# A change to a kernel

A Trainium2 kernel in raw Bass. Each change is traced through the code before it is run; then its result is given, and at the end why.

## The inputs

From the reference program:

~~~python
kernel_name = 'mk_xattn_ffn_d4_seqx_r8_77b4ba'
~~~

The reference program's inputs, by name, type and shape:

~~~text
x: float32 [16, 64, 512]
ctx_4096: float32 [16, 64, 512]
mask_1x1xSxS2_ff0: float32 [1, 1, 64, 64]
L0_xattn_Wq: float32 [64, 64]
L0_xattn_bq: float32 [64]
L0_xattn_Wk: float32 [64, 64]
L0_xattn_bk: float32 [64]
L0_xattn_Wv: float32 [64, 64]
L0_xattn_bv: float32 [64]
L0_xattn_Wo: float32 [64, 64]
L0_xattn_bo: float32 [64]
L0_ffn_A: float32 [8, 16, 512]
L0_ffn_B: float32 [8, 512, 16]
L0_ffn_Wr: float32 [8, 512]
L0_ffn_br: float32 [8]
L1_xattn_Wq: float32 [1536, 512]
L1_xattn_Wk: float32 [384, 512]
L1_xattn_Wv: float32 [384, 512]
L1_xattn_Wo: float32 [512, 1536]
L1_ffn_A: float32 [4, 16, 512]
L1_ffn_B: float32 [4, 512, 16]
L1_ffn_Wr: float32 [4, 512]
L2_xattn_q_proj_w: float32 [4096, 512]
L2_xattn_k_proj_w: float32 [1024, 512]
L2_xattn_v_proj_w: float32 [1024, 512]
L2_xattn_o_proj_w: float32 [512, 4096]
L2_xattn_q_norm_w: float32 [128]
L2_xattn_k_norm_w: float32 [128]
L2_ffn_W_base: float32 [512, 512]
L2_ffn_b_base: float32 [512]
L2_ffn_W_router: float32 [8, 512]
L2_ffn_b_router: float32 [8]
L2_ffn_lora_A: float32 [8, 512, 16]
L2_ffn_lora_B: float32 [8, 16, 512]
L3_xattn_Wq: float32 [512, 4096]
L3_xattn_Wk: float32 [512, 1024]
L3_xattn_Wv: float32 [512, 1024]
L3_xattn_Wo: float32 [4096, 512]
L3_xattn_q_norm_w: float32 [128]
L3_xattn_k_norm_w: float32 [128]
L3_ffn_weight_packed: int32 [4096, 32]
L3_ffn_weight_scales: float32 [4096]
L3_ffn_weight_zeros: float32 [4096]
L3_ffn_bias: float32 [512]
~~~

## The kernel

This version passes the check below. Parts that the changes do not touch are left out, as marked.

~~~python
from contextlib import ExitStack
import numpy as np
import concourse.bass as bass
from concourse import mybir
ALU = mybir.AluOpType
ACT = mybir.ActivationFunctionType
AX = mybir.AxisListType
F32 = mybir.dt.float32
F32R = mybir.dt.float32r
I32 = mybir.dt.int32
P = 128
D = 512
KD = D // P
B, S = 16, 64
T = B * S // P
HG = 4
NB = 2
W0 = 16
H0 = 8
PAD0 = W0 // 2
KW = D + W0
# ... lines 22 to 44 left out
def build(nc, a):
# ... lines 46 to 48 left out
    F0 = Experts(8, 16, False, 2, 0)
# ... lines 50 to 54 left out
    steps0 = [(p, w) for p in range(2) for w in range(W0)]
    direct = lambda p, w: w >= W0 - 2 or (p == 0 and w < 2)
# ... lines 57 to 69 left out
    with ExitStack() as ctx:
        used = nc.sbuf_usable_end - nc.sbuf_bytes_remaining
        def at(name, shape, dt, offset):
            n = int(np.prod(shape[1:])) * 4
            return nc.alloc_sbuf_tensor_at(name, shape, dt, offset=offset), offset + (n + 31) // 32 * 32
# ... lines 75 to 79 left out
        w_at = o
# ... lines 81 to 109 left out
        xn = [None, None]
        for s in range(2):
            xn[s], o = at(f"xn{s}", [P, D], F32, o)
        bias, o = at("bias_rows", [P, D], F32, o)
        bias_at = o
        o += 256
        work = o
        qkh = [None, None]; vh = [None] * 4; vl = [None] * 4
        sq, o = at("squares", [P, QC], F32, work)
# ... lines 119 to 123 left out
        qT, o = at("qT", [P, HG * P], F32, o)
        kT, o = at("kT", [P, 2 * P], F32, o)
# ... lines 126 to 136 left out
        assert o <= nc.sbuf_usable_end, o - nc.sbuf_usable_end
        lr, o = at("low_logits", [P, T, 136], F32, work)
        gated, o = at("gated", [P, T, P], F32, o)
        gT, o = at("gatedT", [P, T, P], F32, o)
        Bf, o = at("expert_out", [P, D], F32, o)
        z, o = at("z", [P, T, 8], F32, o)
        z2, o = at("z2", [P, T, 8], F32, o)
        z3, o = at("z3", [P, T, 8], F32, o)
        zr, o = at("zr", [P, T], F32, o)
        zs, o = at("zs", [P, T], F32, o)
        zt, o = at("zt", [P, T], F32, o)
        pair, o = at("pairs", [P, T, 8, 8], F32, o)
        pair2, o = at("pairs2", [P, T, 4, 4], F32, o)
        gates, o = at("gates", [P, T, 8], F32, o)
        assert o <= nc.sbuf_usable_end
        packed, o = at("packed", [P, 4, 256], I32, wo_at)
        low4, o = at("low4", [P, 4, 256], I32, o)
        wdq, o = at("w_dequant", [P, 4, 8, 32, 2], F32, o)
        assert o <= w_end
        wsc, o = at("w_scales", [P, 4, 8], F32, bias_at)
        wze, o = at("w_zeros", [P, 4, 8], F32, o)
        WQh[2], o = at("f0_hi", [P, KD, F0.cols], F32R, w_at)
        WQl[2], o = at("f0_lo", [P, KD, F0.cols], F32R, o)
        ctxn, _ = at("ctxn", [P, T, D], F32, o)
        o_bh, o = at("o_by_head", [P, HD, D], F32, o)
        assert o <= wo0_at
        ctxT, o = at("ctxT", [P, KD, B * S], F32, wo0_at)
        v0_at = o
        V0, o = at("v_padded", [P, T, KW], F32, o)
        o_l0, _ = at("o_l0", [P, T, D], F32, o)
        K0, o = at("k_padded", [P, T, KW], F32, o)
        E0, o = at("head_sum", [P, 2, 32], F32, o)
        w0, o = at("w_l0", [P, 4, P], F32, o)
        b0, o = at("b_l0", [P, 4], F32, o)
# ... lines 171 to 189 stand in the diff
            ps[name] = ctx.enter_context(nc.psum_tensor("ps_" + name, [P, 512], F32))
        sems = {}
        def sem(name):
            if name not in sems:
                sems[name] = ctx.enter_context(nc.semaphore(name))
            return sems[name]
        STEP = {
            "pe": ["kv_mm", "q_mm", "qkT_mm", "s_mm", "pT_mm", "av_mm", "y_mm"],
            "act": ["v_hi", "qT_ev", "exp", "pT_hi", "oT_hi", "squared"],
            "dve": ["v_lo", "hat", "hat_k", "kT_ev", "smax", "ssub", "ssum", "srec", "prob", "pT_lo", "oT_lo", "x_add", "sumsq", "meansq"],
            "pool": ["rnorm"],
        }
        block = ctx.enter_context(nc.Block())
        def prime(eng, who):
            for name in STEP[who]:
                eng.sem_inc(sem(name), START)
        def tile_of(H, k, t, s):
            return H[:, k, 2 * t:2 * t + 2, :, s].rearrange("p b j -> p (b j)")
        def row(t3, i):
            return t3[:, bass.ds(i, 1), :].rearrange("p a b -> p (a b)")
        def bh_rows(t):
            r = 32 * (t % 4) + 16 * (t // 4)
            return slice(r, r + 16)
        e_bank = lambda j: ps[("s", "pT", "oT")[j % 3]]
        out_bank = lambda t: ps[("s", "pT", "oT", "y")[t % 4]]
        def lr_bank(t, cols):
            return ps["kT"][:, 256 * t:256 * t + cols] if t < 2 else ps[("s", "pT")[t % 2]][:, 0:cols]
        def dense_bank(t):
            return ps["qT"] if t == 0 else ps[("y", "oT", "kT")[(t - 1) % 3]]
        def norm_bank(phase, t):
            if phase % 2:
                return ps[("q", "kv")[t % 2]]
            return ps[("s", "pT", "qT", "kT", "s", "pT", "s", "pT")[t]]
        @block.sync
        def _(sp):
            sp.dma_start(w0[:, :, :], a["w0"]).then_inc(sem("w0_in"), 16)
            sp.dma_start(b0[:, :], a["b0"]).then_inc(sem("b0_in"), 16)
            for h in range(T // 2):
                sp.dma_start(ctxn[:, 2 * h:2 * h + 2, :], a["ctx"][2 * h * P:2 * (h + 1) * P, :].rearrange("(t p) d -> p t d", p=P))\
                    .then_inc(sem(f"ctx_in{h}"), 16)
            sp.dma_start(E0[:, :, :], a["head_sum"]).then_inc(sem("e_in"), 16)
# ... lines 231 to 237 left out
            sp.dma_start(bias[:, :], a["f2_bias"].partition_broadcast(P)).then_inc(sem("small_in"), 16)
# ... lines 239 to 248 left out
            def load_group(l, g, name):
                for c in range(KD):
                    load(c, l.c0 + g * CHUNKS + c, a[name + "_qkv"][bass.ds(g, 1), c].rearrange("o p n -> (o p) n"))
                for c in range(2):
                    load(c, l.c0 + g * CHUNKS + KD + c,
                         a[name + "_o"][bass.ds(g, 1), :, c * STG:c * STG + l.o_cols(c)].rearrange("o p n -> (o p) n"))
            for c in range(2):
                load(c, F0.c0 + c, a["f0_ar"][c])
            sp.wait_ge(sem("pads"), 2)
            for t in range(T):
                sp.wait_ge(sem("v_ev"), t + 1)
                for k in range(4):
                    sp.dma_start(Vb[bh_rows(t), 2 * k:2 * k + 2, :], V0[32 * k:32 * k + 32, t, :]).then_inc(sem("vb_in"), 16)
            for c in range(2, KD):
                load(c, F0.c0 + c, a["f0_ar"][c])
# ... lines 264 to 273 left out
            for g in range(0, L1.groups):
                load_group(L1, g, "l1")
            load_experts(F1, a["f1_ar"])
            sp.wait_ge(sem("x_add"), L1.end)
            sp.dma_start(Bf[0:F1.er, :], a["f1_b"]).then_inc(sem("ff_in"), 16)
            for g in range(0, L2.groups):
                load_group(L2, g, "l2")
            load_experts(F2, a["f2_ar"])
            sp.wait_ge(sem("x_add"), L2.end)
            sp.dma_start(Bf[:, :], a["f2_b"]).then_inc(sem("ff_in"), 16)
            for g in range(0, L3.groups):
                load_group(L3, g, "l3")
            sp.wait_ge(sem("bias_add"), T)
            sp.dma_start(bias[:, :], a["f3_bias"].partition_broadcast(P)).then_inc(sem("bias_in"), 16)
            sp.wait_ge(sem("y_mm"), L3.end - T)
            sp.dma_start(packed[:, :, :], a["packed"].rearrange("(t p) c -> p t c", p=P)).then_inc(sem("pk_in"), 16)
            for t in range(T):
                sp.wait_ge(sem("dense_add"), T + t + 1)
                sp.dma_start(a["out"][t * P:(t + 1) * P, :], X[:, t, :]).then_inc(sem("out"), 16)
            sp.wait_ge(sem("out"), 16 * T)
# ... lines 294 to 300 stand in the diff
                    pe.matmul(out, sh, mh, start=(k == 0), stop=False)
                    pe.matmul(out, sh, ml, start=False, stop=False)
                    last = pe.matmul(out, sl, mh, start=False, stop=(k == n - 1))
                return last
            def norm_T(phase, t):
                pe.wait_ge(sem("ln_xn"), phase * T + t + 1)
                last_user = t - 2 if phase % 2 or t >= 6 else t - 4
                if last_user >= 0:
                    pe.wait_ge(sem("ln_lo"), (phase - 1) * T + last_user + 1)
                bank = norm_bank(phase, t)
                for k in range(KD):
                    last = pe.transpose(bank[:, k * P:(k + 1) * P], xn[t % 2][:, k * P:(k + 1) * P], ident[:, :])
# ... lines 313 to 349 stand in the diff
                    if direct(p, w):
                        pe.wait_ge(sem("pv"), j + 1)
                    else:
                        pe.wait_ge(sem("pair"), pair_no[j] + 1)
                    for d in range(4):
                        if j == W0:
                            pe.wait_ge(sem("acc_ev"), d + 1)
                        pe.matmul(ps_acc[:, d, :], ident[:, :], prod_of[j % RING][:, d, :], start=(w == 0),
                                  stop=(w == W0 - 1), skip_group_check=True).then_inc(sem("acc_mm"), 1)
                def weight_sum(w):
                    pe.wait_ge(sem("e_exp"), w + 1)
                    pe.matmul(ps["y"][:, :], ident[:, :], dots[:, w, :], start=(w == 0), stop=(w == W0 - 1),
                              skip_group_check=True).then_inc(sem("e_sum"), 1)
                def out(t):
                    pe.wait_ge(sem(f"o_in{t}"), 64)
                    if t >= 4:
                        pe.wait_ge(sem("x_l0"), t - 3)
                    pe.matmul(out_bank(t)[:, :], w0[:, 3, :], o_l0[:, t, :], start=True, stop=True).then_inc(sem("y_l0"), 1)
                pe.wait_ge(sem("small_in"), SMALL)
                pe.wait_ge(sem("e_cast"), 1)
                for j in added:
                    if j == W0:
                        for w in range(W0 // 2, W0):
                            weight_sum(w)
                    add_products(j)
                    if j < W0 and added.index(j) < W0 // 2:
# ... lines 376 to 381 left out
            def dequantised_T(k):
                pe.wait_ge(sem("wdq"), 2)
                bank = ps[("qT", "kT", "s", "pT")[k]]
                wk = wdq[:, :, :, :, :].rearrange("p t g j e -> p t (g j e)")
                for o_ in range(4):
                    last = pe.transpose(bank[:, o_ * P:(o_ + 1) * P], wk[:, o_, k * P:(k + 1) * P], ident[:, :])
                last.then_inc(sem("wdq_T"), 1)
            def experts(f, phase, index, x_done, part=None):
# ... lines 390 to 395 left out
                products = lambda t, c: [(tile_of(HTh, k, t, 1), tile_of(HTl, k, t, 1), wh[:, k, c], wl[:, k, c])
                                         for k in range(KD)]
                def low_rank(t):
                    if cols:
# ... lines 400 to 402 left out
                        passes(lr_bank(t, cols), products(t, slice(off, off + cols)))\
                            .then_inc(sem("lr_mm"), 1)
                def dense(t):
                    if off:
# ... lines 407 to 409 left out
                        elif t == 1:
                            pe.wait_ge(sem("x_add"), x_done)
                        elif t == 3 and f is not None:
                            pe.wait_ge(sem("lr_ev"), index * T + 2)
                        passes(dense_bank(t)[:, :], products(t, slice(0, D))).then_inc(sem("dense_mm"), 1)
                def gates_T(h):
                    pe.wait_ge(sem("gated"), 2 * index + h + 1)
                    for j in range(4):
                        last = pe.transpose(ps[("qT", "kT")[h]][0:f.er, j * P:j * P + P],
                                            gated[:, 4 * h + j, 0:f.er], ident[:, :])
                    last.then_inc(sem("gT_mm"), 1)
                def expand(t):
# ... lines 422 to 424 left out
                    pe.matmul(ps[("oT", "y", "q", "kv")[t % 4]][:, :], gT[0:f.er, t, :], Bf[0:f.er, :],
# ... lines 426 to 437 left out
                elif index == 0:
# ... lines 439 to 471 left out
            def attention(l, phase, fill):
                d, cols = l.d, l.cols
                def project(n, t, slot, g):
# ... lines 475 to 479 left out
                    for j in range(l.tiles):
# ... lines 481 to 484 left out
                        last = passes(ps["kv"][:, j * 2 * d:(j + 1) * 2 * d],
                                      [(st_(HTh, k), st_(HTl, k), WQh[slot][:, k, HG * d:cols],
                                        WQl[slot][:, k, HG * d:cols]) for k in range(KD)])
                    last.then_inc(sem("kv_mm"), 1)
# ... lines 489 to 493 left out
                def transpose_qk(n):
# ... lines 495 to 498 left out
                    for h in range(HG):
                        pe.transpose(ps["qT"][0:d, h * P:(h + 1) * P], hat[:, h * d:(h + 1) * d], ident[:, :])
                    for j in range(l.tiles):
                        last = pe.transpose(ps["kT"][0:d, j * P:(j + 1) * P],
                                            hat[:, (HG + j) * d:(HG + j + 1) * d], ident[:, :])
                    last.then_inc(sem("qkT_mm"), 1)
                def scores(n):
# ... lines 506 to 508 left out
                    for hp in range(2):
                        for b in range(NB):
                            c = (hp * NB + b) * l.keys
                            last = pe.matmul(ps["s"][:, c:c + l.keys], qT[0:d, (b * 2 + hp) * P:(b * 2 + hp + 1) * P],
                                             kT[0:d, b * l.keys:(b + 1) * l.keys], start=True, stop=True)
                    last.then_inc(sem("s_mm"), 1)
                def transpose_p(n):
                    pe.wait_ge(sem("prob"), n + 1)
                    pe.wait_ge(sem("pT_lo"), n)
                    if l.tiles == 2:
                        for b in range(NB):
                            for hp in range(2):
                                c = (hp * NB + b) * P
                                last = pe.transpose(ps["pT"][:, (b * 2 + hp) * P:(b * 2 + hp + 1) * P],
                                                    sc[:, c:c + P], ident[:, :])
                    else:
                        for hp in range(2):
                            last = pe.transpose(ps["pT"][:, hp * P:(hp + 1) * P], sc[:, hp * P:(hp + 1) * P],
                                                ident[:, :])
                    last.then_inc(sem("pT_mm"), 1)
                def values(n, v):
# ... lines 530 to 532 left out
                    if l.tiles == 2:
                        for b in range(NB):
                            c = slice(b * 2 * P, (b + 1) * 2 * P)
                            last = passes(ps["oT"][0:d, c], [(vh[v][:, b * d:(b + 1) * d], vl[v][:, b * d:(b + 1) * d],
                                                              pTh[:, c], pTl[:, c])])
                    else:
                        last = passes(ps["oT"][0:d, :], [(vh[v][:, 0:d], vl[v][:, 0:d], pTh[:, :], pTl[:, :])])
                    last.then_inc(sem("av_mm"), 1)
# ... lines 541 to 566 left out
                for i in range(0, l.groups // 2):
                    for s in range(2 * T):
# ... lines 569 to 582 left out
                        if s < 2 * T - 2:
                            full_step()
                            continue
# ... lines 586 to 610 left out
            experts(F0, 1, 0, 0)
# ... lines 612 to 620 left out
        def _(act):
            prime(act, "act")
            act.sem_inc(sem("dots_ev"), 2)
# ... lines 624 to 634 left out
            def cut_experts(f, only=None):
                n = f.cols + (D if f.dense else 0)
                for c in range(KD) if only is None else (only,):
                    cut_hi(c, f.c0 + c, WQh[f.slot][:, c, 0:n], P, n)
            def cut_chunk(l, c, slot, g=None):
                k = l.c0 + c + (0 if g is None else g * CHUNKS)
                if c < KD:
                    cut_hi(c, k, WQh[slot][:, c, 0:l.cols], P, l.cols)
                else:
                    n = l.o_cols(c - KD)
                    cut_hi(c, k, WOh[slot][:, 2 * (c - KD):2 * (c - KD) + n // D, :].rearrange("p h n -> p (h n)"),
                           P, n)
            def norm_x(phase, t):
                act.wait_ge(sem("ln_shift"), 2 * phase + t // 4 + 1)
                if t >= 2:
                    act.wait_ge(sem("ln_T"), (phase - 1) * T + t - 1)
                act.activation(xn[t % 2][:, :], X[:, t, :], ACT.Identity, bias=shift[:, t:t + 1],
                               scale=rstd[:, t:t + 1]).then_inc(sem("ln_xn"), 1)
            def norm_hi(phase, t):
                act.wait_ge(sem("ln_T"), (phase - 1) * T + t + 1)
                copy(HTh[:, :, 2 * t:2 * t + 2, :, 1], norm_bank(phase, t)[:, :].rearrange("p (k b j) -> p k b j", k=KD, b=NB))\
# ... lines 656 to 672 stand in the diff
                def first_weights(w):
                    if w < 6:
                        act.wait_ge(sem("e_sub"), w // 2 + 1)
                    else:
                        act.wait_ge(sem("e_sub_pool"), w - 5)
                    if w >= 3:
                        act.wait_ge(sem("pv"), w - 2)
                    exp_of(w, e_bank(w)[:, :]).then_inc(sem("e_ps"), 1)
                    exp_of(w, dots[:, w, :]).then_inc(sem("e_exp"), 1)
                def second_weights(w):
                    act.wait_ge(sem("e_exp"), w + 1)
                    act.wait_ge(sem("pv"), W0 + w - 2)
                    copy(e_bank(W0 + w)[:, :], dots[:, w, :]).then_inc(sem("e_ps"), 1)
                def acc_out(d):
                    act.wait_ge(sem("acc_mm"), 4 * (added.index(W0) - 1) + d + 1)
                    copy(o_bh[:, d, :], ps_acc[:, d, :]).then_inc(sem("acc_ev"), 1)
                for w in range(W0):
                    dots_out(w)
                    if w == 2:
                        act.wait_ge(sem("small_in"), SMALL)
                        copy(ident_r[:, :], ident[:, :]).then_inc(sem("e_cast"), 1)
                    if 4 <= w < 4 + KD:
                        cut_experts(F0, w - 4)
                for w in range(W0):
                    first_weights(w)
                for w in range(W0):
# ... lines 699 to 705 left out
            def experts(f, phase, cuts):
# ... lines 707 to 715 left out
                def gates_T(h):
                    act.wait_ge(sem("gT_mm"), 2 * index + h + 1)
                    copy(gT[0:f.er, 4 * h:4 * h + 4, :].rearrange("p t n -> p (t n)"),
                         ps[("qT", "kT")[h]][0:f.er, :]).then_inc(sem("gT_ev"), 1)
# ... lines 720 to 750 left out
            def dequantised_hi(k):
                act.wait_ge(sem("wdq_T"), k + 1)
                copy(WQh[1][:, k, 0:D], ps[("qT", "kT", "s", "pT")[k]][:, :]).then_inc(sem("wdq_hi"), 1)
            def attention(l, f, phase):
                d = l.d
                def v_and_squares(n, v):
                    act.wait_ge(sem("kv_mm"), n + 1)
                    act.wait_ge(sem("av_mm"), n - 3)
                    kv = ps["kv"][:, 0:l.tiles * 2 * d].rearrange("p (j c) -> p j c", j=l.tiles)
                    if l.norm_eps is not None:
                        act.wait_ge(sem("sumsq"), n - NORM0)
                        act.activation(sq[:, HG * d:(HG + l.tiles) * d].rearrange("p (j c) -> p j c", j=l.tiles),
                                       kv[:, :, 0:d], ACT.Square)
                    copy(vh[v][:, 0:l.tiles * d].rearrange("p (j c) -> p j c", j=l.tiles), kv[:, :, d:2 * d])\
# ... lines 765 to 768 left out
                def qT_out(n):
                    act.wait_ge(sem("qkT_mm"), n + 1)
                    act.wait_ge(sem("s_mm"), n)
                    copy(qT[0:d, :].rearrange("p (b h q) -> p h b q", b=NB, h=HG),
                         ps["qT"][0:d, :].rearrange("p (h b q) -> p h b q", h=HG, b=NB)).then_inc(sem("qT_ev"), 1)
# ... lines 774 to 777 left out
                def pT_out(n):
                    act.wait_ge(sem("pT_mm"), n + 1)
                    act.wait_ge(sem("av_mm"), n)
                    if l.tiles == 2:
                        copy(pTh[:, :], ps["pT"][:, :]).then_inc(sem("pT_hi"), 1)
                    else:
                        for b in range(NB):
                            last = copy(pTh[b * S:(b + 1) * S, b * 2 * P:(b + 1) * 2 * P],
                                        block_of(b))
                        last.then_inc(sem("pT_hi"), 1)
                def block_of(b):
                    return ps["pT"][b * S:(b + 1) * S, 0:2 * P]
                by_head = lambda v: v[0:d, :].rearrange("p (h b q) -> p b h q", h=HG, b=NB)
                from_batch = lambda v: v[0:d, :].rearrange("p (b h q) -> p b h q", b=NB, h=HG)
                def oT_out(n):
                    act.wait_ge(sem("av_mm"), n + 1)
                    act.wait_ge(sem("y_mm"), n)
                    if not l.packed:
                        copy(by_head(oTh), from_batch(ps["oT"])).then_inc(sem("oT_hi"), 1)
                        return
                    copy(by_head(oTh)[:, :, 0:3], from_batch(ps["oT"])[:, :, 0:3])
                    for c in range(3):
                        last = copy(oTh[d:P, c * P:(c + 1) * P].rearrange("p (b q) -> p b q", b=NB), tail_of(c))
                    last.then_inc(sem("oT_hi"), 1)
                def tail_of(c):
                    return ps["oT"][c * 32:(c + 1) * 32, :].rearrange("p (b h q) -> p h b q", b=NB, h=HG)[:, 3]
# ... lines 804 to 815 left out
                for i in range(0, l.groups // 2):
                    for s in range(2 * T):
# ... lines 818 to 840 left out
                        if 0 <= c < CHUNKS:
# ... lines 842 to 845 left out
                            else:
# ... lines 847 to 849 left out
                                if c < KD and f is not None:
                                    if i > last_i - 1:
                                        act.wait_ge(sem("y_mm"), n - 1)
                                        cut_experts(f, c)
# ... lines 854 to 885 left out
            experts(F0, 1, cuts)
# ... lines 887 to 900 left out
        def _(pool):
# ... lines 902 to 912 left out
            def cut_experts(f, chunks=range(KD)):
                n = f.cols + (D if f.dense else 0)
                for c in chunks:
                    cut_lo(c, f.c0 + c, WQl[f.slot][:, c, 0:n], WQh[f.slot][:, c, 0:n], P, n)
# ... lines 917 to 925 left out
            def norm_rstd(phase, h):
                tt = slice(4 * h, 4 * h + 4)
                pool.wait_ge(sem("ln_mv"), phase * T + 4 * h + 4)
                if phase:
                    pool.wait_ge(sem("ln_xn"), (phase - 1) * T + 4 * h + 4)
                pool.tensor_scalar(ve[:, tt], mv[:, tt, 1], LNEPS, None, ALU.add).then_inc(sem("ln_ve"), 1)
                pool.tensor_scalar(mneg[:, tt], mv[:, tt, 0], -1.0, None, ALU.mult).then_inc(sem("ln_ve"), 1)
                pool.wait_ge(sem("ln_ve"), 4 * phase + 2 * h + 2)
                pool.tensor_tensor(rstd[:, tt], ve[:, tt], mhalf[:, 0:4], ALU.pow).then_inc(sem("ln_rstd"), 1)
                pool.wait_ge(sem("ln_rstd"), 2 * phase + h + 1)
                pool.tensor_tensor(shift[:, tt], mneg[:, tt], rstd[:, tt], ALU.mult).then_inc(sem("ln_shift"), 1)
            def attention(l, f, phase):
# ... lines 938 to 948 left out
                for i in range(0, l.groups // 2):
                    for s in range(2 * T):
# ... lines 951 to 956 left out
                                norms(n + 2)
                        c = s % T - 1
                        if 0 <= c < CHUNKS:
                            slot = slots[(s // T + 1) % 2]
                            if s < T:
                                cut_chunk(l, c, slot, i * 2 + 1)
                            else:
                                if i < last_i:
                                    cut_chunk(l, c, slot, i * 2 + 2)
                                if c < KD and f is not None:
                                    if i > last_i - 1:
                                        cut_experts(f, (c,))
                        if s == 2 * T - 4:
                            if i > last_i - 1:
                                norm_rstd(phase + 1, 0)
                norm_rstd(phase + 1, 1)
            def add_bias(phase, tiles):
                for t in tiles:
                    pool.wait_ge(sem("ln_xn"), phase * T + t + 1)
# ... lines 976 to 982 stand in the diff
            def pair_sum(j):
                pool.wait_ge(sem("pv"), j + 2)
                even, odd = prod_of[j % RING], prod_of[j % RING + 1]
                pool.tensor_tensor(even[:, :, :], even[:, :, :], odd[:, :, :], ALU.add).then_inc(sem("pair"), 1)
            def over_sum(k):
                pool.wait_ge(sem("acc_ev"), 2 * k + 2)
                pool.wait_ge(sem("rec"), 1)
                oo = o_bh[:, 2 * k:2 * k + 2, :]
                pool.tensor_tensor(oo, oo, rec[:, :].unsqueeze(1).to_broadcast([P, 2, D]), ALU.mult).then_inc(sem("o_first"), 1)
            for j in pair_no:
                if j == W0 + 10:
                    over_sum(0)
                    over_sum(1)
                pair_sum(j)
            norm_rstd(1, 0)
            norm_rstd(1, 1)
            def cut_ctx(c):
                pool.wait_ge(sem("ctx_hi"), c + 1)
                sub(HTl[:, c, :, :, 0], ctxT[:, c, :].rearrange("p (b j) -> p b j", b=B),
# ... lines 1002 to 1031 left out
        def _(dve):
# ... lines 1033 to 1050 left out
            def windowed_attention():
                for pad in (K0, V0):
                    dve.memset(pad[:, :, 0:PAD0], 0.0)
                    dve.memset(pad[:, :, PAD0 + D:KW], 0.0).then_inc(sem("pads"), 1)
                dve.memset(mx0[:, :], -3.0e38).then_inc(sem("max_l0"), 1)
                dve.wait_ge(sem("b0_in"), 16)
                def v_out(t):
                    dve.wait_ge(sem("l0_mm"), 2 * t + 2)
                    dve.tensor_scalar(V0[:, t, PAD0:PAD0 + D], ps[("q", "kv", "s", "qT", "kT", "pT")[(2 * t + 1) % 6]][:, :],
                                      b0[:, 2:3], None, ALU.add).then_inc(sem("v_ev"), 1)
                def norm_x(t):
                    dve.wait_ge(sem("ln_shift"), t // 4 + 1)
                    if t >= 2:
                        dve.wait_ge(sem("l0_mm"), 2 * T + t - 1)
                    dve.tensor_scalar(xn[t % 2][:, :], X[:, t, :], mv[:, t, 0:1], rstd[:, t:t + 1],
                                      ALU.subtract, ALU.mult).then_inc(sem("ln_xn"), 1)
                for t in range(T):
                    if t < 4:
                        v_out(t)
                    dve.wait_ge(sem(f"x_in{t // 2}"), 16)
                    stats(t)
                    if t == 3:
                        mean_var(0, 0)
                    elif t == 5:
                        v_out(4)
                        v_out(5)
                        norm_x(0)
                        norm_x(1)
                    elif t == 7:
                        mean_var(0, 1)
                        v_out(6)
                        v_out(7)
# ... lines 1083 to 1111 stand in the diff
                        mx0[:, :].unsqueeze(1).to_broadcast([P, 2, D])).then_inc(sem("e_sub"), 1)
                def weighted(j):
                    p, w = steps0[j]
                    dve.wait_ge(sem("e_ps"), j + 1)
                    if j >= RING:
                        name, count = released[j - RING]
                        dve.wait_ge(sem(name), count)
                    dve.tensor_tensor(prod_of[j % RING][:, :, :], e_bank(j)[:, :].unsqueeze(1).to_broadcast([P, 4, D]),
                                      Vb[:, 4 * p:4 * p + 4, w:w + D], ALU.mult).then_inc(sem("pv"), 1)
                def over_sum(k):
                    dve.wait_ge(sem("acc_mm"), 4 * (len(added) - 1) + 2 * k + 2)
                    dve.tensor_tensor(o_bh[:, 4 + 2 * k:6 + 2 * k, :], ps_acc[:, 2 * k:2 * k + 2, :],
                                      rec[:, :].unsqueeze(1).to_broadcast([P, 2, D]), ALU.mult).then_inc(sem("o_last"), 1)
                def x_update(t):
                    dve.wait_ge(sem("y_l0"), t + 1)
                    dve.scalar_tensor_tensor(X[:, t, :], out_bank(t)[:, :], b0[:, 3:4], X[:, t, :], ALU.add, ALU.add)\
                        .then_inc(sem("x_l0"), 1)
                def stats_l0(t):
                    dve.wait_ge(sem("x_l0"), t + 1)
                    stats(t)
                dve.wait_ge(sem("vb_in"), 16 * 4 * T)
                for j in range(2 * W0):
                    weighted(j)
                    if j == W0 + 6:
                        dve.wait_ge(sem("e_sum"), W0)
# ... lines 1137 to 1149 left out
            def gating(f, index, h, meanwhile=lambda: None):
                e = f.e
                tt = slice(4 * h, 4 * h + 4)
# ... lines 1153 to 1155 left out
                logits = lr[:, tt, f.er:f.er + e]
                over_e = lambda v: v[:, tt].unsqueeze(2).to_broadcast([P, 4, e])
                zv, ev, wv, gv = z[:, tt, 0:e], z2[:, tt, 0:e], z3[:, tt, 0:e], gates[:, tt, 0:e]
                pv, qv = pair[:, tt, 0:e, 0:e], pair2[:, tt, :, :]
                r1, s1, t1 = zr[:, tt], zs[:, tt], zt[:, tt]
                as_j = lambda v: v.unsqueeze(2).to_broadcast([P, 4, e, e])
                as_e = lambda v: v.unsqueeze(3).to_broadcast([P, 4, e, e])
                if index != 1:
                    link(dve.tensor_tensor(zv, logits, rb[index // 2][:, 0:e].unsqueeze(1).to_broadcast([P, 4, e]), ALU.add))
                if index == 0:
# ... lines 1166 to 1169 left out
                    link(dve.tensor_reduce(s1, ev, AX.X, ALU.add))
                    link(dve.reciprocal(t1, s1))
                    link(dve.scalar_tensor_tensor(gv, ev, e * 32.0 / 16.0, over_e(zt), ALU.mult, ALU.mult))
                elif index == 1:
# ... lines 1174 to 1177 left out
                    link(dve.tensor_tensor(qv, qv,
                                           tri[:, :].rearrange("p (a b) -> p a b", a=e).unsqueeze(1).to_broadcast([P, 4, e, e]),
                                           ALU.mult))
                    link(dve.tensor_tensor(pv, pv, qv, ALU.add))
                    link(dve.tensor_reduce(wv, pv, AX.X, ALU.add))
                    meanwhile()
                    dve.wait_ge(sem("gate_exp"), 2 + h + 1)
                    link(dve.scalar_tensor_tensor(ev, wv, 1.5, ev, ALU.is_lt, ALU.mult))
                    link(dve.tensor_reduce(s1, ev, AX.X, ALU.add))
                    link(dve.reciprocal(t1, s1))
                    link(dve.scalar_tensor_tensor(gv, ev, 4.0, over_e(zt), ALU.mult, ALU.mult))
                else:
# ... lines 1190 to 1192 left out
                    link(dve.tensor_reduce(wv, pv, AX.X, ALU.add))
                    link(dve.tensor_scalar(wv, wv, 1.0, None, ALU.is_lt))
                    dve.tensor_reduce(r1, wv, AX.X, ALU.add)
                    link(dve.tensor_tensor(ev, wv, zv, ALU.mult))
                    link(dve.tensor_reduce(s1, ev, AX.X, ALU.add))
                    link(dve.reciprocal(t1, r1))
                    link(dve.scalar_tensor_tensor(s1, s1, -1.0, t1, ALU.add, ALU.mult))
                    link(dve.tensor_tensor(ev, zv, over_e(zs), ALU.subtract))
                    link(dve.tensor_scalar(gv, ev, 0.0, None, ALU.max))
                dve.tensor_tensor(gated[:, tt, 0:f.er].rearrange("p t (e r) -> p t e r", e=e),
                                  lr[:, tt, 0:f.er].rearrange("p t (e r) -> p t e r", e=e),
                                  gv.unsqueeze(3).to_broadcast([P, 4, e, f.r]), ALU.mult).then_inc(sem("gated"), 1)
            def dense_add(n_dense, tiles):
                for t in tiles:
                    dve.wait_ge(sem("dense_mm"), n_dense + t + 1)
                    dve.wait_ge(sem("bias_add"), n_dense + t + 1)
                    dve.tensor_tensor(X[:, t, :], X[:, t, :], dense_bank(t)[:, :], ALU.add)\
                        .then_inc(sem("dense_add"), 1)
            def experts(f, phase):
                index = (phase - 1) // 2
                dense = (lambda *tiles: dense_add(0, tiles)) if f.dense else (lambda *tiles: None)
                def x_update(t):
                    dve.wait_ge(sem("ff_mm"), index * T + t + 1)
                    dve.tensor_tensor(X[:, t, :], X[:, t, :], ps[("oT", "y", "q", "kv")[t % 4]][:, :], ALU.add)\
# ... lines 1217 to 1256 left out
            def attention(l, norm_w, phase, dequantise=None):
                d, keys = l.d, l.keys
                nq = HG + l.tiles
                def v_rest(n, v):
                    dve.wait_ge(sem("v_hi"), n + 1)
                    kv = ps["kv"][:, 0:l.tiles * 2 * d].rearrange("p (j c) -> p j c", j=l.tiles)
                    sub(vl[v][:, 0:l.tiles * d].rearrange("p (j c) -> p j c", j=l.tiles), kv[:, :, d:2 * d],
                        vh[v][:, 0:l.tiles * d].rearrange("p (j c) -> p j c", j=l.tiles).bitcast(F32))\
                        .then_inc(sem("v_lo"), 1)
                def sum_squares(n):
# ... lines 1267 to 1270 left out
                    dve.tensor_reduce(ss[:, 0:nq], sq[:, 0:nq * d].rearrange("p (h c) -> p h c", h=nq), AX.X, ALU.add)\
# ... lines 1272 to 1274 left out
                    dve.tensor_scalar(ms[:, 0:nq], ss[:, 0:nq], 1.0 / d, l.norm_eps, ALU.mult, ALU.add)\
                        .then_inc(sem("meansq"), 1)
                def hats(n, p):
# ... lines 1278 to 1280 left out
                    kv = ps["kv"][:, 0:l.tiles * 2 * d].rearrange("p (j c) -> p j c", j=l.tiles)[:, :, 0:d]
                    k_out = qkh[p][:, HG * d:nq * d].rearrange("p (j c) -> p j c", j=l.tiles)
                    if l.norm_eps is None:
                        dve.tensor_copy(k_out, kv).then_inc(sem("hat_k"), 1)
                        dve.tensor_copy(qkh[p][:, 0:HG * d], ps["q"][:, 0:HG * d]).then_inc(sem("hat"), 1)
                    else:
                        dve.wait_ge(sem("rnorm"), n - NORM0 + 1)
                        dve.tensor_tensor(k_out, kv, rs[:, HG:nq].unsqueeze(2).to_broadcast([P, l.tiles, d]), ALU.mult)\
                            .then_inc(sem("hat_k"), 1)
                        dve.tensor_tensor(qkh[p][:, 0:HG * d].rearrange("p (h c) -> p h c", h=HG),
                                          ps["q"][:, 0:HG * d].rearrange("p (h c) -> p h c", h=HG),
                                          rs[:, 0:HG].unsqueeze(2).to_broadcast([P, HG, d]), ALU.mult)\
                            .then_inc(sem("hat"), 1)
                def kT_out(n):
                    dve.wait_ge(sem("qkT_mm"), n + 1)
                    dve.wait_ge(sem("s_mm"), n)
                    src = ps["kT"][0:d, 0:l.tiles * P]
                    if norm_w is None:
                        dve.tensor_copy(kT[0:d, 0:l.tiles * P], src).then_inc(sem("kT_ev"), 1)
                    else:
                        dve.tensor_scalar(kT[0:d, 0:l.tiles * P], src, norm_w, None, ALU.mult).then_inc(sem("kT_ev"), 1)
# ... lines 1302 to 1304 left out
                def score_rest(n):
                    dve.wait_ge(sem("s_mm"), n + 1)
                    dve.wait_ge(sem("pT_mm"), n)
                    if l.masked:
                        dve.scalar_tensor_tensor(s3, p3, l.scale, mask[:, :].unsqueeze(1).to_broadcast([P, 4, keys]),
                                                 ALU.mult, ALU.add).then_inc(sem("masked"), 1)
# ... lines 1311 to 1317 left out
                def probs(n):
                    dve.wait_ge(sem("exp"), n + 1)
                    dve.tensor_reduce(ssum[:, :], s3, AX.X, ALU.add).then_inc(sem("ssum"), 1)
# ... lines 1321 to 1323 left out
                    dve.tensor_tensor(s3, s3, over_k(srec), ALU.mult).then_inc(sem("prob"), 1)
                def pT_rest(n):
                    dve.wait_ge(sem("pT_hi"), n + 1)
                    if l.tiles == 2:
                        sub(pTl[:, :], ps["pT"][:, :], pTh[:, :].bitcast(F32)).then_inc(sem("pT_lo"), 1)
                    else:
                        for b in range(NB):
                            c = slice(b * 2 * P, (b + 1) * 2 * P)
                            r = slice(b * S, (b + 1) * S)
                            last = sub(pTl[r, c], ps["pT"][r, 0:2 * P], pTh[r, c].bitcast(F32))
                        last.then_inc(sem("pT_lo"), 1)
                by_head = lambda v: v[0:d, :].rearrange("p (h b q) -> p b h q", h=HG, b=NB)
                from_batch = lambda v: v[0:d, :].rearrange("p (b h q) -> p b h q", b=NB, h=HG)
                def oT_rest(n):
                    dve.wait_ge(sem("oT_hi"), n + 1)
                    if not l.packed:
                        sub(by_head(oTl), from_batch(ps["oT"]), by_head(oTh).bitcast(F32)).then_inc(sem("oT_lo"), 1)
                        return
                    sub(by_head(oTl)[:, :, 0:3], from_batch(ps["oT"])[:, :, 0:3], by_head(oTh)[:, :, 0:3].bitcast(F32))
                    for c in range(3):
                        out, hi = [v[d:P, c * P:(c + 1) * P].rearrange("p (b q) -> p b q", b=NB) for v in (oTl, oTh)]
                        last = sub(out, tail_of(c), hi.bitcast(F32))
                    last.then_inc(sem("oT_lo"), 1)
                def tail_of(c):
                    return ps["oT"][c * 32:(c + 1) * 32, :].rearrange("p (b h q) -> p h b q", b=NB, h=HG)[:, 3]
                def x_update(n, t):
                    dve.wait_ge(sem("y_mm"), n + 1)
                    dve.tensor_tensor(X[:, t, :], X[:, t, :], ps["y"][:, :], ALU.add).then_inc(sem("x_add"), 1)
# ... lines 1352 to 1368 left out
                for i in range(0, l.groups // 2):
                    for s in range(2 * T):
# ... lines 1371 to 1392 left out
                        if s < 2 * T - 2:
# ... lines 1394 to 1402 left out
                            continue
# ... lines 1404 to 1425 left out
            def dequantised_lo(k):
                dve.wait_ge(sem("wdq_hi"), k + 1)
                sub(WQl[1][:, k, 0:D], ps[("qT", "kT", "s", "pT")[k]][:, :], WQh[1][:, k, 0:D].bitcast(F32))\
                    .then_inc(sem("wdq_lo"), 1)
            def dequantise(step):
# ... lines 1431 to 1434 left out
                elif step == 1:
                    dve.tensor_scalar(packed[:, :, :], packed[:, :, :], 4, 15, ALU.logical_shift_right, ALU.bitwise_and)\
                        .then_inc(sem("nibbles"), 1)
                elif step < 4:
                    nib = (low4, packed)[step - 2]
                    dve.wait_ge(sem("nibbles"), step - 1)
                    dve.tensor_tensor(wdq[:, :, :, :, step - 2], nib[:, :, :].rearrange("p t (g c) -> p t g c", g=8),
                                      wsc[:, :, :].unsqueeze(3).to_broadcast(shape), ALU.mult).then_inc(sem("wdq_mul"), 1)
                else:
                    dve.wait_ge(sem("wdq_mul"), step - 3)
                    w = wdq[:, :, :, :, step - 4]
                    dve.tensor_tensor(w, w, wze[:, :, :].unsqueeze(3).to_broadcast(shape), ALU.add).then_inc(sem("wdq"), 1)
# ... lines 1447 to 1449 left out
            experts(F0, 1)
            attention(L1, None, 2)
            experts(F1, 3)
            for j in range(2):
                dve.tensor_tensor(kw[:, j:j + 1], knorm[:, 2 * j:2 * j + 1], knorm[:, 2 * j + 1:2 * j + 2], ALU.mult)\
# ... lines 1455 to 1466 left out
def kernel(**inputs):
# ... lines 1468 to 1496 left out
    w0 = {n: pair_rows(v["L0_xattn_W" + n]) for n in "qkvo"}
    b0 = {n: np.tile(v["L0_xattn_b" + n], 2) for n in "qkvo"}
    w0["v"], b0["v"], w0["o"] = w0["v"][:, by_head], b0["v"][by_head], w0["o"][by_head]
    arrays = {
# ... lines 1501 to 1506 left out
        "head_sum": head,
        "w0": np.ascontiguousarray(np.stack([w0[n] for n in "qkvo"], 1)),
        "b0": np.ascontiguousarray(np.stack([b0[n] for n in "qkvo"], 1)),
# ... lines 1510 to 1542 left out
~~~

## The check

Each version is built for the chip and then run in the instruction-level simulator with its race detector on. The run must end, and the outputs must be finite and agree with the reference within bounds. A version can fail by a data race, a semaphore race, a deadlock, NaN or inf, wrong values, a read of memory that it has not written, or a refusal by the build. The simulator fills memory that was never written with NaN and refuses most reads of bytes that still belong to an earlier tile. The race detector takes semaphore waits and drains, with what follows from them, as order. Queue order serves between TensorE's matmuls and transposes, except in the row-tile case below; on another engine it does not order a compute instruction's write after an earlier compute instruction's read, whatever the distance. It also counts as data races, when nothing orders them, two engines on one PSUM bank and 32-partition quadrant, reads included; two matmuls from different row tiles of one tiling mode into one bank and quadrant; and two Pool instructions in which different Q7 cores both read or both write the same 16 partitions, the cores being counted from each operand's start partition. A wait on an engine's compute instruction covers its earlier compute instructions. Most reads of SBUF or PSUM bytes last written under another tensor's name are refused, padding included.

## Change 1, to the kernel above

~~~diff
--- before.py
+++ after.py
@@ -171,19 +171,26 @@
         assert o <= w_end
         dots, o = at("dots", [P, W0, D], F32, HT_at)
         Vb, o = at("v_by_head", [P, HD, KW], F32, o)
-        pairs_at = [o, o + 4 * 2 * D]
-        assert o + 2 * 4 * 2 * D <= w_at
-        q0, o = at("q_l0", [P, T, D], F32, work)
-        pairs_at += [o, o + 4 * 2 * D]
-        mx0, o = at("max_l0", [P, D], F32, o + 2 * 4 * 2 * D)
+        ht_rest = o
+        qk_v = [None] * 4; qk_p = [None, None]
+        for s in range(2):
+            qk_v[s], o = at(f"prods{s}", [P, 3, D], F32, o)
+        assert o <= w_at
+        q0, o = at("q_l0", [P, 2, D], F32, work)
+        for s in range(2):
+            qk_p[s], o = at(f"prods_of_two{s}", [P, 2, D], F32, o)
+        for s in range(2, 4):
+            qk_v[s], o = at(f"prods{s}", [P, 3, D], F32, o)
+        slot_bytes = 4 * 4 * D
+        assert o <= work + 3 * slot_bytes
+        mx0, o = at("max_l0", [P, D], F32, work + 3 * slot_bytes)
         rec, o = at("rec_l0", [P, D], F32, o)
         assert o <= nc.sbuf_usable_end
-        pair_of = [at(f"prods{s}", [P, 2, D], F32, pairs_at[s])[0] for s in range(4)]
-        qk_prod = [pair_of[t // 2][:, t % 2, :] for t in range(T)]
-        slot_bytes = 4 * 4 * D
-        prod_at = (work, work + slot_bytes, pairs_at[0], pairs_at[2], v0_at, v0_at + slot_bytes)
+        prod_at = (work, work + slot_bytes, work + 2 * slot_bytes, ht_rest, v0_at, v0_at + slot_bytes)
         prod_of = [at(f"pv_prod{s}", [P, 4, D], F32, prod_at[s])[0] for s in range(RING)]
         with nc.psum_tensor("ps_acc", [P, 4, 512], F32) as ps_acc:
+            pass
+        with nc.psum_tensor("ps_q_l0", [P, 6, 512], F32) as ps_q_l0:
             pass
         ps = {}
         for name in ("q", "kv", "qT", "kT", "s", "pT", "oT", "y"):
@@ -294,7 +301,6 @@
         @block.tensor
         def _(pe):
             prime(pe, "pe")
-            pe.sem_inc(sem("sum_mm"), 4)
             def passes(out, groups):
                 n = len(groups)
                 for k, (sh, sl, mh, ml) in enumerate(groups):
@@ -313,37 +319,44 @@
                 last.then_inc(sem("ln_T"), 1)
             def windowed_attention():
                 banks = ("q", "kv", "s", "qT", "kT", "pT")
+                def evicted(m):
+                    pe.wait_ge(sem("v_ev" if m % 2 else "l0_ev"), m // 2 + 1)
                 pe.wait_ge(sem("w0_in"), 16)
-                for m in range(3 * T):
-                    t = m // 2 if m < 2 * T else m - 2 * T
+                for m in range(2 * T):
+                    t = m // 2
                     if m >= 6:
-                        if m % 2 == 0 or m - 6 >= 2 * T:
-                            pe.wait_ge(sem("l0_ev"), (m - 6) // 2 + 1 if m - 6 < 2 * T else m - 5 - T)
-                        else:
-                            pe.wait_ge(sem("v_ev"), (m - 6) // 2 + 1)
-                    if m < 2 * T:
-                        if m % 4 == 0:
-                            pe.wait_ge(sem(f"ctx_in{t // 2}"), 16)
-                        j, moving = 1 + m % 2, ctxn[:, t, :]
+                        evicted(m - 6)
+                    if m % 4 == 0:
+                        pe.wait_ge(sem(f"ctx_in{t // 2}"), 16)
+                    pe.matmul(ps[banks[m % 6]][:, :], w0[:, 1 + m % 2, :], ctxn[:, t, :], start=True, stop=True)\
+                        .then_inc(sem("l0_mm"), 1)
+                for t in range(T):
+                    pe.wait_ge(sem("ln_xn"), t + 1)
+                    if t >= 2:
+                        evicted((12, 13, 15, 10, 14, 11)[t - 2])
+                    out_q = ps[("y", "oT")[t]][:, :] if t < 2 else ps_q_l0[:, t - 2, :]
+                    pe.matmul(out_q, w0[:, 0, :], xn[t % 2][:, :], start=True, stop=True).then_inc(sem("l0_mm"), 1)
+                def head_sums(w):
+                    bank = ps[("y", "oT")[w % 2]]
+                    if w < 2:
+                        pe.wait_ge(sem("l0_ev"), T + w + 1)
                     else:
-                        pe.wait_ge(sem("ln_xn"), t + 1)
-                        j, moving = 0, xn[t % 2][:, :]
-                    pe.matmul(ps[banks[m % 6]][:, :], w0[:, j, :], moving, start=True, stop=True).then_inc(sem("l0_mm"), 1)
-                def head_sums(w, h, m):
-                    pe.wait_ge(sem("prod"), w * (T // 2) + (m + 1))
-                    if m == 0:
                         pe.wait_ge(sem("dots_ev"), w + 1)
-                    for e in range(2):
-                        t = 2 * m + e
+                    def head_sum(t, moving, first):
                         c = 32 * (t % 4)
-                        last = pe.matmul(ps[("y", "oT")[h]][c:c + 32, :], E0[:, t // 4, :], qk_prod[t],
-                                         start=(t < 4), stop=(t >= 4))
+                        return pe.matmul(bank[c:c + 32, :], E0[:, t // 4, :], moving, start=first, stop=not first)
+                    for k in range(2):
+                        pe.wait_ge(sem("prod_v"), 2 * w + k + 1)
+                        for e in range(3):
+                            last = head_sum(2 + 3 * k + e, qk_v[(2 * w + k) % 4][:, e, :], 3 * k + e < 4)
+                        last.then_inc(sem("sum_mm"), 1)
+                    pe.wait_ge(sem("prod_p"), w + 1)
+                    for t in range(2):
+                        last = head_sum(t, qk_p[w % 2][:, t, :], False)
                     last.then_inc(sem("sum_mm"), 1)
                 pe.wait_ge(sem("e_in"), 16)
-                for i in range(0, W0 // 2):
-                    for h in range(2):
-                        for m in range(T // 2):
-                            head_sums(i * 2 + h, h, m)
+                for w in range(W0):
+                    head_sums(w)
                 pe.wait_ge(sem("dots_ev"), W0 + 2)
                 def add_products(j):
                     p, w = steps0[j]
@@ -656,17 +669,16 @@
                     .then_inc(sem("ln_hi"), 1)
             def windowed_attention():
                 act.wait_ge(sem("b0_in"), 16)
-                for m in range(3 * T):
-                    t = m // 2 if m < 2 * T else m - 2 * T
-                    j = 1 + m % 2 if m < 2 * T else 0
-                    if j == 2:
-                        continue
-                    dst = (q0[:, t, :], K0[:, t, PAD0:PAD0 + D])[j]
-                    act.wait_ge(sem("l0_mm"), m + 1)
-                    act.activation(dst, ps[("q", "kv", "s", "qT", "kT", "pT")[m % 6]][:, :], ACT.Identity, bias=b0[:, j:j + 1])\
+                for t in range(T):
+                    act.wait_ge(sem("l0_mm"), 2 * t + 1)
+                    act.activation(K0[:, t, PAD0:PAD0 + D], ps[("q", "s", "kT")[t % 3]][:, :], ACT.Identity,
+                                   bias=b0[:, 1:2]).then_inc(sem("l0_ev"), 1)
+                for t in range(2):
+                    act.wait_ge(sem("l0_mm"), 2 * T + t + 1)
+                    act.activation(q0[:, t, :], ps[("y", "oT")[t]][:, :], ACT.Identity, bias=b0[:, 0:1])\
                         .then_inc(sem("l0_ev"), 1)
                 def dots_out(w):
-                    act.wait_ge(sem("sum_mm"), w * (T // 2) + (T // 2 + 4))
+                    act.wait_ge(sem("sum_mm"), 3 * w + 3)
                     copy(dots[:, w, :], ps[("y", "oT")[w % 2]][:, :]).then_inc(sem("dots_ev"), 1)
                 def exp_of(w, out):
                     return act.activation(out, dots[:, w, :], ACT.Exp, scale=float(HD) ** -0.5)
@@ -976,7 +988,22 @@
                     pool.tensor_tensor(X[:, t, :], X[:, t, :], bias[:, :], ALU.add).then_inc(sem("bias_add"), 1)
             norm_rstd(0, 0)
             norm_rstd(0, 1)
-            cut_experts(F0)
+            def running_max(w):
+                pool.wait_ge(sem("dots_ev"), w + 3)
+                pool.wait_ge(sem("max_l0"), w + 1)
+                pool.tensor_tensor(mx0[:, :], mx0[:, :], dots[:, w, :], ALU.max).then_inc(sem("max_l0"), 1)
+            pool.wait_ge(sem("l0_ev"), T + 2)
+            pool.wait_ge(sem("pads"), 2)
+            for w in range(W0):
+                if w >= 2:
+                    pool.wait_ge(sem("sum_mm"), 3 * (w - 2) + 3)
+                pool.tensor_tensor(qk_p[w % 2][:, :, :], q0[:, :, :], K0[:, 0:2, w:w + D], ALU.mult).then_inc(sem("prod_p"), 1)
+                if w >= 2:
+                    running_max(w - 2)
+                if w >= W0 - KD - 2 and w < W0 - 2:
+                    cut_experts(F0, (w - W0 + KD + 2,))
+            running_max(W0 - 2)
+            running_max(W0 - 1)
             pool.wait_ge(sem("max_l0"), W0 + 1)
             for w in range(6, W0):
                 sub(dots[:, w, :], dots[:, w, :], mx0[:, :]).then_inc(sem("e_sub_pool"), 1)
@@ -1083,29 +1110,19 @@
                 for t in range(2, T):
                     norm_x(t)
                 dve.wait_ge(sem("pads"), 2)
-                dve.wait_ge(sem("l0_ev"), 2 * T)
-                def running_max(w):
-                    dve.wait_ge(sem("dots_ev"), w + 3)
-                    dve.wait_ge(sem("max_l0"), w + 1)
-                    dve.tensor_tensor(mx0[:, :], mx0[:, :], dots[:, w, :], ALU.max).then_inc(sem("max_l0"), 1)
-                def products(w, m):
-                    dve.wait_ge(sem("sum_mm"), w * (T // 2) + (m + 1))
-                    tt = slice(2 * m, 2 * m + 2)
-                    dve.tensor_tensor(pair_of[m][:, :, :], q0[:, tt, :], K0[:, tt, bass.ds(w, D)],
-                                      ALU.mult).then_inc(sem("prod"), 1)
-                for w in range(2):
-                    for m in range(T // 2):
-                        products(w, m)
-                for i in range(1, W0 // 2):
-                    for h in range(2):
-                        for m in range(T // 2):
-                            products(i * 2 + h, m)
-                            if m == 0:
-                                running_max(i * 2 + (h - 2))
-                running_max(W0 - 2)
+                dve.wait_ge(sem("l0_ev"), T)
+                def products(w, k):
+                    tt = slice(2 + 3 * k, 5 + 3 * k)
+                    if w == 0:
+                        dve.wait_ge(sem("l0_mm"), 2 * T + 5 + 3 * k)
+                    elif w >= 2:
+                        dve.wait_ge(sem("sum_mm"), 3 * (w - 2) + k + 1)
+                    dve.scalar_tensor_tensor(qk_v[(2 * w + k) % 4][:, :, :], ps_q_l0[:, 3 * k:3 * k + 3, :], b0[:, 0:1],
+                                             K0[:, tt, w:w + D], ALU.add, ALU.mult).then_inc(sem("prod_v"), 1)
+                for w in range(W0):
+                    for k in range(2):
+                        products(w, k)
                 dve.wait_ge(sem("dots_ev"), W0 + 2)
-                dve.wait_ge(sem("max_l0"), W0)
-                dve.tensor_tensor(mx0[:, :], mx0[:, :], dots[:, W0 - 1, :], ALU.max).then_inc(sem("max_l0"), 1)
                 dve.wait_ge(sem("max_l0"), W0 + 1)
                 for w in range(0, 6, 2):
                     sub(dots[:, w:w + 2, :], dots[:, w:w + 2, :],
~~~

### Trace

1. The diff in order.
   - SBUF layout: `prods0..3` become `[P,3,D]`; `prods_of_two0/1` are new; `q0` shrinks to `[P,2,D]`. `prod_at` is reordered, and `ps_q_l0` `[P,6,512]` is a new PSUM name.
   - PE: the prime of `sum_mm` by 4 goes. The q projections write `y`, `oT` and `ps_q_l0`. `head_sums` takes 3+3+2 tiles and waits on `prod_v`, `prod_p`, `l0_ev` and `dots_ev`.
   - ACT: only K0 and two q tiles are evicted; `dots_out` waits for `3*w+3`.
   - Pool: `cut_experts(F0)` leaves the front and is spread over w=10..13. Products of two tiles and all running maxima are added.
   - DVE: products become `scalar_tensor_tensor` from PSUM, and the running maxima go.

2. SBUF at `work`. `q0` takes 4096 B, `qk_p` 2×4096 and `prods2/3` 2×6144, in all 24576 = 3×8192, so `assert o <= work + 3 * slot_bytes` holds with equality. `mx0` stays at work+24576, as before (16384+8192). After `Vb`, two slots need 12288 B where 8192 were asserted. `tile_of` and `cut_ctx` imply H of 4·16·64·2 words, 32768 B each for hi and lo. If both lie from `HT_at` to `w_at`, 65536−32768−16896 = 15872 B remain, taking HD=8. That fits, though the H allocation is left out.

3. PSUM names. `ps_q_l0` is released before `ps` is allocated, like `ps_acc`, so it covers q, kv, qT, kT, s, pT. Is each bank free before the q matmul? t=2..7 go to those banks in that order. Their last users are m=12, 13, 15, 10, 14, 11, exactly the tuple given to `evicted`. Even m waits on `l0_ev`, odd on `v_ev`, with count m//2+1. Closed.

4. Can the projections stall? DVE `norm_x(2)` waits `l0_mm` 17, met by q matmul t=0. PE t=3 needs `v_ev` 7, from `v_out(6)`, which is issued before `norm_x(2)`. ACT evicts q t=0,1 at 17 and 18 and brings `l0_ev` to 10. No stall.

5. DVE products. k=0 waits `l0_mm` 21, which covers q tiles 2..4; k=1 waits 24, tiles 5..7. The operands are one PSUM tensor, a pointer scalar and K0 in SBUF, so the limit of one PSUM input (the Trainium skill, PSUM page) is kept. `dve.wait_ge(sem("l0_ev"), T)` ends ACT's reads of those banks first. At w=15 the K0 slice ends at 527, inside 528. Pads are covered by `pads` 2.

6. Buffer reuse. Product (2,0) uses slot 0 again and waits `sum_mm` 1, PE's read of (0,0). (2,1) waits 2, and (15,1) waits 3·13+2=41, the read of (13,1). Pool at w=2 waits 3, and at w=15 waits 42. All match three increments per w. At w<2 the slots are fresh.

7. Accumulation. The order t=2,3,4,5 starts quadrants 64, 96, 0, 32; then 6, 7, 0, 1 add to 64, 96, 0, 32. Each quadrant gets one start and one add, and all use the full rows. The zero region is per quadrant (the Trainium skill, PSUM page), so no sum is cleared.

8. `y`/`oT` reuse: w=0 waits `l0_ev` 9, w=1 waits 10, w=2 waits `dots_ev` 3, which is the prime 2 plus `dots_out(0)`. ACT w=15 waits `sum_mm` 48, the last value. Closed.

9. `max_l0`: the DVE memset gives 1, Pool waits 1 before its first maximum, and the last gives 17. Every increment after the memset's follows a wait, so no two compete. Pool's operands all start at partition 0, so cores keep their own 16. Overwriting `q0` with `pv_prod0` follows `dots_ev` 18, hence PE's wait for `prod_p` 16. Closed.

10. The removed block: Pool used to do `cut_experts(F0)` right after the norms. Now chunk 0 is cut at w=10, chunk 3 at w=13. Who depends on Pool's cut? `cut_lo(c, k, lo, hi, ...)` takes a staging slot and the hi part, so the slot cannot be refilled by `load` until Pool has cut it. SP issues F0 chunks 0 and 1, then the V transfers, then chunks 2 and 3. ACT cuts hi chunk 2 after `dots_out(6)`.

11. How many staging slots? The bodies of `load`, `cut_hi` and `cut_lo` are left out. The calls narrow it: output chunks are loaded with `load(c, ...)` for c=0,1 but cut with c=4,5. If c names the slot, its count divides 4: two or four. A group has 6 chunks; only with two does c modulo the count follow k in steady rotation. With four the order would be 0,1,2,3,0,1,0,1. SP's split at `range(2)` also fits two slots. Two is likely, not proven.

12. With two slots, by hand. Load 2 waits for Pool's cut of chunk 0. ACT does `dots_out(6)`, so `dots_ev` = 9, then blocks in `cut_experts(F0, 2)`. PE `head_sums(8)` runs with `dots_ev` 9, `sum_mm` becomes 27, and `head_sums(9)` waits for 10. Pool at w=9 passes `sum_mm` 24 and writes `prod_p`, then `running_max(7)` waits `dots_ev` 10. That needs `dots_out(7)`, behind ACT's blocked cut. Pool never reaches w=10, where chunk 0 would be cut. The cycle is SP load 2, Pool cut 0, ACT `dots_out(7)`, ACT cut 2, SP load 2. Before the change Pool sat in the cuts ahead of any wait on `dots_ev`, so chunk 0 was released right after ACT's w=4.

13. With four slots, loads 2 and 3 need no cut. ACT passes w=6 and 7, `dots_ev` goes on to 18 and Pool reaches w=10..13. Later SP loads would simply wait. No hang then.

14. Remaining places. ACT's write to e_bank `s` follows `e_sub`, which is after all DVE reads of `ps_q_l0`. PE's `ps_acc` matmuls follow `pv`. Both closed. `prod_of[2]` and `prod_of[3]` only exchange addresses, and neither overlaps the other slots.

15. Weighing. Arithmetic, banks, slots and names all close. The one open dependence is Pool's late cut of F0 against ACT's early cut at w=4..7. On the likelier two-slot staging the hang is certain on every schedule. With four slots the version would be expected to pass. The forecast is a deadlock around w=7 of the dot products.

Verdict before the run: it deadlocks (chance of passing: 34 in 100).

### Result

The version was refused by the build.

~~~text
AssertionError: tensor_tensor on nc.gpsimd: max with in0 dt.float32, in1 dt.float32 and out dt.float32 has no Pool-engine datapath: with a floating-point out the Pool engine runs only pow, or add, subtract and mult on floating-point inputs (neuron-cc: NCC_IBIR766 "the Pool engine only supports pow/add/subtract/mult for float TensorTensor", or NCC_IXCG966 / NCC_IXCG083 when in0 is a 32- or 64-bit integer); use nc.vector.tensor_tensor
  line 1557, in kernel: build(nc, aps)
  line 912, in build: @block.gpsimd
  line 1002, in _: running_max(w - 2)
  line 994, in running_max: pool.tensor_tensor(mx0[:, :], mx0[:, :], dots[:, w, :], ALU.max).then_inc(sem("max_l0"), 1)
~~~

## Trying a fix

The build refuses `pool.tensor_tensor(mx0[:, :], mx0[:, :], dots[:, w, :], ALU.max)`. With a float output, Pool's `tensor_tensor` runs only pow, or add, subtract and mult on float inputs, and `mx0` and `dots` are both F32. The change set this off by moving `running_max` from DVE to Pool; the printed message stops at its first call, `running_max(w - 2)`, and the two calls after the loop carry the same fault. A repair can form all 16 maxima on an engine whose `tensor_tensor` has `max` on F32. DVE had them, owns the memset of `mx0`, and can issue each one between two products. Pool keeps its products of two tiles and the spread cuts. The other printed Pool operations of the change are multiplications, so no second line needs this cure.

~~~diff
--- before.py
+++ after.py
@@ -989,8 +989,4 @@
             norm_rstd(0, 0)
             norm_rstd(0, 1)
-            def running_max(w):
-                pool.wait_ge(sem("dots_ev"), w + 3)
-                pool.wait_ge(sem("max_l0"), w + 1)
-                pool.tensor_tensor(mx0[:, :], mx0[:, :], dots[:, w, :], ALU.max).then_inc(sem("max_l0"), 1)
             pool.wait_ge(sem("l0_ev"), T + 2)
             pool.wait_ge(sem("pads"), 2)
@@ -999,10 +995,6 @@
                     pool.wait_ge(sem("sum_mm"), 3 * (w - 2) + 3)
                 pool.tensor_tensor(qk_p[w % 2][:, :, :], q0[:, :, :], K0[:, 0:2, w:w + D], ALU.mult).then_inc(sem("prod_p"), 1)
-                if w >= 2:
-                    running_max(w - 2)
                 if w >= W0 - KD - 2 and w < W0 - 2:
                     cut_experts(F0, (w - W0 + KD + 2,))
-            running_max(W0 - 2)
-            running_max(W0 - 1)
             pool.wait_ge(sem("max_l0"), W0 + 1)
             for w in range(6, W0):
@@ -1112,4 +1104,8 @@
                 dve.wait_ge(sem("pads"), 2)
                 dve.wait_ge(sem("l0_ev"), T)
+                def running_max(w):
+                    dve.wait_ge(sem("dots_ev"), w + 3)
+                    dve.wait_ge(sem("max_l0"), w + 1)
+                    dve.tensor_tensor(mx0[:, :], mx0[:, :], dots[:, w, :], ALU.max).then_inc(sem("max_l0"), 1)
                 def products(w, k):
                     tt = slice(2 + 3 * k, 5 + 3 * k)
@@ -1123,4 +1119,8 @@
                     for k in range(2):
                         products(w, k)
+                        if k == 0 and w >= 2:
+                            running_max(w - 2)
+                running_max(W0 - 2)
+                running_max(W0 - 1)
                 dve.wait_ge(sem("dots_ev"), W0 + 2)
                 dve.wait_ge(sem("max_l0"), W0 + 1)
~~~

The maxima become legal and `max_l0` still ends at 17. The risk is the hang of step 12. With two slots and ACT held before `dots_out(7)`, products 8 are done, PE brings `sum_mm` to 27, and Pool enters w=10 and cuts chunk 0. Then `dots_ev` 10 admits `head_sums(9)`, `sum_mm` 30 and the cut of chunk 1. No cycle remains. Left-out staging code and the DVE block, not yet built, are the remaining doubt. Chance of passing: 82 in 100.

The patched version passed the check.

The run confirms that the build accepts the version with the maxima on DVE and that the whole check passes; it was not run on a chip. The patch cures the fault. It gives up the part of the change that put the 16 maxima on Pool: they stand again in DVE's queue, the first 14 among the products and the last two after all of them, so not each one lies between two products. The forecast's two-slot case is a guess at left-out staging code, which the pass does not settle.

## Why change 1 failed

The deciding rule is the builder's, stated in its message: a Pool `tensor_tensor` with a floating-point output has no `max`. Semaphore values and data play no part. Before change 1 the running maximum was a `dve.tensor_tensor`, and that alone protected it. The Trainium skill's GPSIMD page names max among elementwise work for VectorE, as a matter of speed.

On a chip. The build refuses this version, so no program exists and nothing reaches a chip.

The trace in hindsight. Step 9 went wrong. It took the new Pool maximum, counted `max_l0` to 17, checked that the operands start at partition 0, and closed without asking whether Pool can run `ALU.max` on F32. The printed code offered a hint: the other `tensor_tensor` calls printed in full on Pool use `ALU.add`, `ALU.mult` and `ALU.pow`, and the lines removed by the diff had the maximum on `dve`.

Step 15's "Arithmetic, banks, slots and names all close" repeated the gap. Both outcomes it offered, a deadlock with two slots and a pass with four, were wrong for this version: the build refuses it whatever the number of slots.

Step 12's cycle is a separate matter, conditional on two staging slots and never run. Its waits count as written: Pool at w=9 needs `dots_ev` 10. The patched version takes that wait off Pool, so its pass shows neither how many slots there are nor whether the cycle was real.

To carry over. When a change moves an elementwise instruction to Pool, check its ALU operation together with the dtypes of inputs and output before tracing any semaphore: a floating-point `tensor_tensor` with `ALU.max` is refused there.
